# Front-end rework of the first convolution: column ranges, the high/low operand splits, engine assignment and the semaphores that gate the first taps

A Trainium2 kernel in raw Bass, reviewed for correctness before it was run.

## The reference

~~~python
import numpy as np
import jax
import jax.numpy as jnp
def _softmax(x, axis=-1):
    return jax.nn.softmax(x, axis=axis)
def _gelu(x):
    return jax.nn.gelu(x, approximate=True)
def _silu(x):
    return jax.nn.silu(x)
def _sigmoid(x):
    return jax.nn.sigmoid(x)
def _layernorm(x, axis=-1, eps=1e-05):
    m = jnp.mean(x, axis=axis, keepdims=True)
    v = jnp.var(x, axis=axis, keepdims=True)
    return (x - m) / jnp.sqrt(v + eps)
def _scatter_add(tgt, idx, src, axis=0):
    return tgt.at[idx].add(src)
def _segment_sum(src, seg, n):
    return jax.ops.segment_sum(src, seg, n)
kernel_name = 'mk_conv_preact_d2_conv_nchw256_r4_79ef8e'
def setup_inputs(seed: int=0):
    np.random.seed(seed)
    _w = jnp.asarray
    def _rec_inputs():
        import jax
        import jax.numpy as jnp
        _gk = jax.random.key(seed)
        x = 7.22e-05 + 1 * jax.random.normal(jax.random.fold_in(_gk, 1), (8, 64, 16, 16), jnp.float32)
        return x
    x = _rec_inputs()
    def _L0_conv_setup():
        import jax, jax.numpy as jnp
        import numpy as np
        N_, C_, H_, W_ = (8, 64, 16, 16)
        HEADS = 8
        KS = 3
        K2 = KS * KS
        OUT = 64
        HD = OUT // HEADS
        STRIDE = 1
        PAD = 1
        def _conv2d(x, w, b):
            out = jax.lax.conv_general_dilated(x, w, (STRIDE, STRIDE), [(PAD, PAD), (PAD, PAD)], dimension_numbers=('NCHW', 'OIHW', 'NCHW'))
            return out + b[None, :, None, None]
        key = jax.random.key(seed)
        ks = jax.random.split(key, 8)
        s = 0.05
        return {'input_features': jax.random.normal(ks[0], (N_, C_, H_, W_), jnp.float32), 'Wq': jax.random.normal(ks[1], (OUT, C_), jnp.float32) * s, 'Wk': jax.random.normal(ks[2], (OUT, C_), jnp.float32) * s, 'Wv': jax.random.normal(ks[3], (OUT, C_), jnp.float32) * s, 'off_w': jax.random.normal(ks[4], (HEADS * K2 * 2, C_, KS, KS), jnp.float32) * 0.01, 'off_b': jnp.zeros((HEADS * K2 * 2,), jnp.float32), 'attn_w': jax.random.normal(ks[5], (HEADS * K2, C_, KS, KS), jnp.float32) * 0.01, 'attn_b': jnp.zeros((HEADS * K2,), jnp.float32), 'Wo': jax.random.normal(ks[6], (OUT, OUT), jnp.float32) * s}
    _L0_conv_all = _L0_conv_setup()
    _L0_conv_in = {k: v for k, v in _L0_conv_all.items() if k in ('Wq', 'Wk', 'Wv', 'off_w', 'off_b', 'attn_w', 'attn_b', 'Wo')}
    del _L0_conv_all
    def _L1_conv_setup():
        import jax, jax.numpy as jnp
        import numpy as np
        from jax import lax
        EPS = 1e-05
        GROUPS = 32
        def conv2d(x, w, padding):
            return lax.conv_general_dilated(x, w, window_strides=(1, 1), padding=[(padding, padding), (padding, padding)], dimension_numbers=('NCHW', 'OIHW', 'NCHW'))
        def group_norm(x, gamma, beta):
            B, C, H, W = x.shape
            xg = x.reshape(B, GROUPS, C // GROUPS, H, W)
            mean = xg.mean(axis=(2, 3, 4), keepdims=True)
            var = xg.var(axis=(2, 3, 4), keepdims=True)
            xn = ((xg - mean) * lax.rsqrt(var + EPS)).reshape(B, C, H, W)
            return xn * gamma[None, :, None, None] + beta[None, :, None, None]
        def top_pool(x):
            return lax.cummax(x, axis=2, reverse=True)
        def left_pool(x):
            return lax.cummax(x, axis=3, reverse=True)
        key = jax.random.key(seed)
        ks = jax.random.split(key, 8)
        B, dim, H, W = (8, 64, 32, 32)
        cdim = 32
        s = lambda fan: 1.0 / np.sqrt(fan)
        return {'x': jax.random.normal(ks[0], (B, dim, H, W), jnp.float32), 'p1_w': jax.random.normal(ks[1], (cdim, dim, 3, 3), jnp.float32) * s(dim * 9), 'p1_b': jnp.zeros((cdim,), jnp.float32), 'p2_w': jax.random.normal(ks[2], (cdim, dim, 3, 3), jnp.float32) * s(dim * 9), 'p2_b': jnp.zeros((cdim,), jnp.float32), 'p_w': jax.random.normal(ks[3], (dim, cdim, 3, 3), jnp.float32) * s(cdim * 9), 'p_gn_g': jnp.ones((dim,), jnp.float32), 'p_gn_b': jnp.zeros((dim,), jnp.float32), 'c1_w': jax.random.normal(ks[4], (dim, dim, 1, 1), jnp.float32) * s(dim), 'gn1_g': jnp.ones((dim,), jnp.float32), 'gn1_b': jnp.zeros((dim,), jnp.float32), 'c2_w': jax.random.normal(ks[5], (dim, dim, 3, 3), jnp.float32) * s(dim * 9), 'c2_b': jnp.zeros((dim,), jnp.float32)}
    _L1_conv_all = _L1_conv_setup()
    _L1_conv_in = {k: v for k, v in _L1_conv_all.items() if k in ('p1_w', 'p1_b', 'p2_w', 'p2_b', 'p_w', 'p_gn_g', 'p_gn_b', 'c1_w', 'gn1_g', 'gn1_b', 'c2_w', 'c2_b')}
    del _L1_conv_all
    return {'x': x, 'L0_conv_Wq': _L0_conv_in['Wq'], 'L0_conv_Wk': _L0_conv_in['Wk'], 'L0_conv_Wv': _L0_conv_in['Wv'], 'L0_conv_off_w': _L0_conv_in['off_w'], 'L0_conv_off_b': _L0_conv_in['off_b'], 'L0_conv_attn_w': _L0_conv_in['attn_w'], 'L0_conv_attn_b': _L0_conv_in['attn_b'], 'L0_conv_Wo': _L0_conv_in['Wo'], 'L1_conv_p1_w': _L1_conv_in['p1_w'], 'L1_conv_p1_b': _L1_conv_in['p1_b'], 'L1_conv_p2_w': _L1_conv_in['p2_w'], 'L1_conv_p2_b': _L1_conv_in['p2_b'], 'L1_conv_p_w': _L1_conv_in['p_w'], 'L1_conv_p_gn_g': _L1_conv_in['p_gn_g'], 'L1_conv_p_gn_b': _L1_conv_in['p_gn_b'], 'L1_conv_c1_w': _L1_conv_in['c1_w'], 'L1_conv_gn1_g': _L1_conv_in['gn1_g'], 'L1_conv_gn1_b': _L1_conv_in['gn1_b'], 'L1_conv_c2_w': _L1_conv_in['c2_w'], 'L1_conv_c2_b': _L1_conv_in['c2_b']}
def reference(x, L0_conv_Wq, L0_conv_Wk, L0_conv_Wv, L0_conv_off_w, L0_conv_off_b, L0_conv_attn_w, L0_conv_attn_b, L0_conv_Wo, L1_conv_p1_w, L1_conv_p1_b, L1_conv_p2_w, L1_conv_p2_b, L1_conv_p_w, L1_conv_p_gn_g, L1_conv_p_gn_b, L1_conv_c1_w, L1_conv_gn1_g, L1_conv_gn1_b, L1_conv_c2_w, L1_conv_c2_b):
    import jax
    import jax.numpy as jnp
    def _L0_conv_ref(input_features, Wq, Wk, Wv, off_w, off_b, attn_w, attn_b, Wo):
        import jax, jax.numpy as jnp
        import numpy as np
        N_, C_, H_, W_ = (8, 64, 16, 16)
        HEADS = 8
        KS = 3
        K2 = KS * KS
        OUT = 64
        HD = OUT // HEADS
        STRIDE = 1
        PAD = 1
        def _conv2d(x, w, b):
            out = jax.lax.conv_general_dilated(x, w, (STRIDE, STRIDE), [(PAD, PAD), (PAD, PAD)], dimension_numbers=('NCHW', 'OIHW', 'NCHW'))
            return out + b[None, :, None, None]
        x = input_features
        N, C, H, W = x.shape
        q = jnp.einsum('oc,nchw->nohw', Wq, x)
        k = jnp.einsum('oc,nchw->nohw', Wk, x)
        v = jnp.einsum('oc,nchw->nohw', Wv, x)
        offsets = _conv2d(x, off_w, off_b)
        aw = jax.nn.sigmoid(_conv2d(x, attn_w, attn_b))
        Ho, Wo_sp = (offsets.shape[2], offsets.shape[3])
        gx_base = jnp.linspace(-1.0, 1.0, Wo_sp)
        gy_base = jnp.linspace(-1.0, 1.0, Ho)
        off = offsets.reshape(N, HEADS, K2, 2, Ho, Wo_sp)
        gx = gx_base[None, None, None, None, :] + off[:, :, :, 0] * (2.0 / W)
        gy = gy_base[None, None, None, :, None] + off[:, :, :, 1] * (2.0 / H)
        xp = (gx + 1.0) * 0.5 * (W - 1)
        yp = (gy + 1.0) * 0.5 * (H - 1)
        x0 = jnp.floor(xp).astype(jnp.int32)
        y0 = jnp.floor(yp).astype(jnp.int32)
        x1 = x0 + 1
        y1 = y0 + 1
        wx1 = xp - x0
        wx0 = 1.0 - wx1
        wy1 = yp - y0
        wy0 = 1.0 - wy1
        vf = v.reshape(N, HEADS, HD, H * W)
        def corner(yi, xi, wgt):
            valid = ((yi >= 0) & (yi < H) & (xi >= 0) & (xi < W)).astype(v.dtype)
            idx = (jnp.clip(yi, 0, H - 1) * W + jnp.clip(xi, 0, W - 1)).reshape(N, HEADS, -1)
            g = jnp.take_along_axis(vf, idx[:, :, None, :], axis=3)
            g = g.reshape(N, HEADS, HD, K2, Ho, Wo_sp)
            return g * (wgt * valid)[:, :, None]
        sampled = corner(y0, x0, wy0 * wx0) + corner(y0, x1, wy0 * wx1) + corner(y1, x0, wy1 * wx0) + corner(y1, x1, wy1 * wx1)
        awr = aw.reshape(N, HEADS, K2, Ho, Wo_sp)
        head_out = jnp.einsum('nhckxy,nhkxy->nhcxy', sampled, awr)
        combined = head_out.reshape(N, OUT, Ho, Wo_sp)
        return jnp.einsum('oc,nchw->nohw', Wo, combined)
    def _L1_conv_ref(x, p1_w, p1_b, p2_w, p2_b, p_w, p_gn_g, p_gn_b, c1_w, gn1_g, gn1_b, c2_w, c2_b):
        import jax, jax.numpy as jnp
        import numpy as np
        from jax import lax
        EPS = 1e-05
        GROUPS = 32
        def conv2d(x, w, padding):
            return lax.conv_general_dilated(x, w, window_strides=(1, 1), padding=[(padding, padding), (padding, padding)], dimension_numbers=('NCHW', 'OIHW', 'NCHW'))
        def group_norm(x, gamma, beta):
            B, C, H, W = x.shape
            xg = x.reshape(B, GROUPS, C // GROUPS, H, W)
            mean = xg.mean(axis=(2, 3, 4), keepdims=True)
            var = xg.var(axis=(2, 3, 4), keepdims=True)
            xn = ((xg - mean) * lax.rsqrt(var + EPS)).reshape(B, C, H, W)
            return xn * gamma[None, :, None, None] + beta[None, :, None, None]
        def top_pool(x):
            return lax.cummax(x, axis=2, reverse=True)
        def left_pool(x):
            return lax.cummax(x, axis=3, reverse=True)
        p1 = jax.nn.relu(conv2d(x, p1_w, 1) + p1_b[None, :, None, None])
        pool1 = top_pool(p1)
        p2 = jax.nn.relu(conv2d(x, p2_w, 1) + p2_b[None, :, None, None])
        pool2 = left_pool(p2)
        p_gn1 = group_norm(conv2d(pool1 + pool2, p_w, 1), p_gn_g, p_gn_b)
        gn1 = group_norm(conv2d(x, c1_w, 0), gn1_g, gn1_b)
        relu1 = jax.nn.relu(p_gn1 + gn1)
        out = jax.nn.relu(conv2d(relu1, c2_w, 1) + c2_b[None, :, None, None])
        return out
    def _gn(v, G=32, eps=1e-05):
        B_, C_, H_, W_ = v.shape
        g = v.reshape(B_, G, C_ // G, H_, W_)
        m = jnp.mean(g, axis=(2, 3, 4), keepdims=True)
        s = jnp.var(g, axis=(2, 3, 4), keepdims=True)
        return ((g - m) / jnp.sqrt(s + eps)).reshape(v.shape)
    def _ln_c(v, eps=1e-06):
        m = jnp.mean(v, axis=1, keepdims=True)
        s = jnp.var(v, axis=1, keepdims=True)
        return (v - m) / jnp.sqrt(s + eps)
    def _ln_t(v, eps=1e-05):
        m = jnp.mean(v, axis=-1, keepdims=True)
        s = jnp.var(v, axis=-1, keepdims=True)
        return (v - m) / jnp.sqrt(s + eps)
    def _to_tokens(v):
        B_, C_, H_, W_ = v.shape
        return v.reshape(B_, C_, H_ * W_).transpose(0, 2, 1)
    def _from_tokens(t, like):
        B_, C_, H_, W_ = like.shape
        return t.transpose(0, 2, 1).reshape(B_, C_, H_, W_)
    x = x + _L0_conv_ref(_gn(x), L0_conv_Wq, L0_conv_Wk, L0_conv_Wv, L0_conv_off_w, L0_conv_off_b, L0_conv_attn_w, L0_conv_attn_b, L0_conv_Wo)
    x = x + _L1_conv_ref(_gn(x), L1_conv_p1_w, L1_conv_p1_b, L1_conv_p2_w, L1_conv_p2_b, L1_conv_p_w, L1_conv_p_gn_g, L1_conv_p_gn_b, L1_conv_c1_w, L1_conv_gn1_g, L1_conv_gn1_b, L1_conv_c2_w, L1_conv_c2_b)
    return x
_drawn_inputs = setup_inputs
def setup_inputs(seed=0):
    import zlib
    import numpy as np
    out = dict(_drawn_inputs(seed))
    spreads = {'L0_conv_off_b': (0.0, 0.1),
     'L0_conv_attn_b': (0.0, 0.8),
     'L1_conv_p1_b': (0.0, 0.481),
     'L1_conv_p2_b': (0.0, 0.746),
     'L1_conv_p_gn_g': (1.0, 0.2),
     'L1_conv_p_gn_b': (0.0, 0.277),
     'L1_conv_gn1_g': (1.0, 0.2),
     'L1_conv_gn1_b': (0.0, 0.1),
     'L1_conv_c2_b': (0.0, 0.1)}
    factors = {'L0_conv_attn_w': 3.18}
    for name, (base, spread) in spreads.items():
        noise = np.random.default_rng([zlib.crc32(name.encode()), seed]).standard_normal(out[name].shape)
        drawn = base * np.exp(spread * noise) if base else spread * noise
        out[name] = jnp.asarray(drawn.astype(out[name].dtype))
    for name, factor in factors.items():
        out[name] = (out[name] * factor).astype(out[name].dtype)
    return out
~~~

## The kernel before

This version passed the check below.

Parts that the change does not touch are left out, as marked.

~~~python
from contextlib import ExitStack
import numpy as np
import concourse.bass as bass
from concourse import mybir
ALU = mybir.AluOpType
ACT = mybir.ActivationFunctionType
F32 = mybir.dt.float32
F32R = mybir.dt.float32r
I32 = mybir.dt.int32
AX_X = mybir.AxisListType.X
N, C, H, W = 8, 64, 16, 16
HEADS, KS = 8, 3
K2 = KS * KS
HD = C // HEADS
CD = 32
P = 128
HALF = N // 2
DUO = 2
HW = H * W
PW = W + 2
NCH = 3 * K2 * HEADS
KHW = K2 * HEADS * W
EPS = 1e-5
LO_ROW = 32
STEP = 0.5 * (W - 1) * (2.0 / W)
CHUNKS = ((0, 2), (2, 4), (6, 4), (10, 4), (14, 2))
NC = len(CHUNKS)
XM = 4
CKM = K2 * XM * HEADS
CXM = XM * HEADS
CVM = XM * C
CONV_BANKS = ((1,), (0, 1), (0, 1), (0, 1), (0,))
WIN = 2
ND = 2 * WIN + 1
PADX = W - 1
VW = W + 2 * PADX
FULL = 2 * (W - 1) + 1
DX = [1, 2, 2, 2, 1]
ROWS = (2, 1, 3, 0, 4)
CELL0 = {2: 0, 1: 5, 3: 10, 0: 15, 4: 18}
CELLS = 21
GROUPS = ((0, 8, 2), (8, 15, 3), (15, 18, 4))
OWN_ROW = 4
APPLY = (4, 2, 1, 3, 0)
RANGES = ((0, 5), (5, 9), (9, PW))
DVE_IMAGES = (N, N // 2, N // 2)
BEFORE = (0, 1, 2, 0, 0)
BETWEEN = (3, 2, 2, 0, 0)
WARM_LOAD, WARM_START, WARM_CHUNK = 11, 16, (0, 0, 0, 16, 10)
WARM_IN = (5, 4, 0)
PARTS = 3
G0, G_IN, G_C1, G_P, NORMS = 0, 1, 3, 5, 7
C_GB = 0
C_GD = C_GB + P
C_RAMP = C_GD + P
C_ID = C_RAMP + 2 * W - 1
NCONST = C_ID + P
def shape_constants():
    c = np.zeros((P, NCONST), np.float32)
    i = np.arange(P)
    c[i, C_ID + i] = 1
# ... lines 62 to 64 left out
    c[:, C_RAMP:C_RAMP + 2 * W - 1] = np.arange(1 - W, W)
    return c
def build(nc, x, consts, w_off, w_v, off_bias, w_o, w12, b12, wp, wc1, wc2, vecs, out):
    with ExitStack() as ctx:
        def sb(name, shape, dt=F32):
            return ctx.enter_context(nc.sbuf_tensor(name, shape, dt))
        def sem(name):
            return ctx.enter_context(nc.semaphore(name))
# ... lines 73 to 123 left out
        with ExitStack() as conv_scope:
            def conv_sb(name, shape, dt=F32R):
                return conv_scope.enter_context(nc.sbuf_tensor(name, shape, dt))
# ... lines 127 to 139 left out
        pre = comb_t[:, :, :].rearrange("p j q -> p (j q)").rearrange("p (n q) -> p n q", q=HW)
        g2 = sb("g2", [P, HALF, PW, PW])
        u_flat = u[:, :, :, :].rearrange("p k x h -> p (k x h)")
        res, x1_b = (u_flat[:, i * HALF * HW:(i + 1) * HALF * HW].rearrange("p (n q) -> p n q", q=HW)
                     for i in range(2))
        psum = ctx.enter_context(nc.psum_tensor("bank", [P, 8, 512], F32))
        bank = [psum[:, i, :] for i in range(8)]
        comb_bank, cell_bank, y0_banks = bank[4], bank[5], bank[6:8]
        ld_x = [sem(f"ld_x{i}") for i in range(2)]
        ld_gb = sem("ld_gb")
        ld_cst = sem("ld_cst")
        pow_warm = sem("pow_warm")
        ld_w0 = [sem(f"ld_w0_{i}") for i in range(4)]
        ld_w12, ld_wp, ld_vec, ld_c = sem("ld_w12"), sem("ld_wp"), sem("ld_vec"), sem("ld_c")
        zeroed = sem("zeroed")
        bias_zero = sem("bias_zero")
        v_zero = sem("v_zero")
        w_high = sem("w_high")
        w_pair_ready = sem("w_pair_ready")
        w_split = sem("w_split")
        g_high = sem("g_high")
        g_low = sem("g_low")
        g_copied = sem("g_copied")
        step = sem("step")
        stats_in = sem("stats_in")
        stats_ps = sem("stats_ps")
        var_ready = sem("var_ready")
        rstd_ready = sem("rstd_ready")
        norm_ready = sem("norm_ready")
        g_zero = sem("g_zero")
        g_ready = sem("g_ready")
        v_ps = sem("v_ps")
        v_ready = sem("v_ready")
        v_moved = [sem(f"v_moved{i}") for i in range(ND)]
        off_ps = sem("off_ps")
        u_ready = sem("u_ready")
# ... lines 176 to 220 left out
        v_dram = nc.dram_tensor("v_rows", [P + 2 * (H - 1) * N, W * C], F32, kind="Internal").ap()
# ... lines 222 to 224 left out
        lo, hi = slice(0, C), slice(C, P)
        def inner(tile, n0, n, part=slice(0, P)):
            return tile[part, n0:n0 + n, 1:H + 1, 1:W + 1]
        def rows_cols(ap):
# ... lines 229 to 247 left out
        def _(sp):
            for k in range(2):
                ns = slice(2 * k, 2 * k + 2)
                sp.dma_start(x_b[lo, ns, :], x_d[ns].rearrange("n c p -> c n p")).then_inc(ld_x[k], 16)
            sp.dma_start(cst[:, 0:C_RAMP], consts[:, 0:C_RAMP]).then_inc(ld_gb, 16)
            sp.dma_start(w_raw, w_off).then_inc(ld_w0[1], 16)
            sp.wait_ge(bias_zero, 1)
            for row in (0, LO_ROW):
                sp.dma_start(bias_s[row:row + 1, :], off_bias).then_inc(ld_w0[2], 16)
            for rows in (lo, hi):
                sp.dma_start(w_v_s[rows, :], w_v).then_inc(ld_w0[0], 16)
            sp.dma_start(w_o_s[:, :], w_o).then_inc(ld_w0[3], 16)
            sp.dma_start(cst[:, C_RAMP:], consts[:, C_RAMP:]).then_inc(ld_cst, 16)
            sp.dma_start(vec_s[:, :], vecs).then_inc(ld_vec, 16)
# ... lines 262 to 296 left out
            sp.wait_ge(stored, 2 * 16 * HALF)
        @block.gpsimd
        def _(pool):
            nc.gpsimd.memset(ones[:, :], 1.0).then_inc(zeroed, 1)
            nc.gpsimd.memset(bias_s[:, :], 0.0).then_inc(bias_zero, 1)
            nc.gpsimd.memset(half_pow[:, :], -0.5)
            nc.gpsimd.memset(g_pair[:, PW - 1, :, :].bitcast(F32), 0.0)
            nc.gpsimd.memset(ones_r[:, :].bitcast(F32), 1.0)
            nc.gpsimd.memset(w_v_pair[:, :].bitcast(F32), 0.0)
            nc.gpsimd.memset(w_pair[:, 1::2, :].bitcast(F32), 0.0).then_inc(zeroed, 1)
            nc.gpsimd.memset(v[:, :, :, :], 0.0).then_inc(v_zero, 1)
            pool.wait_ge(zeroed, 2)
            nc.gpsimd.tensor_tensor(pow_out[:, :], ones[:, :], half_pow[:, 0:1], ALU.pow).then_inc(pow_warm, 1)
            def rstd(s, cols):
                pool.wait_ge(var_ready, s + 1)
                nc.gpsimd.tensor_tensor(ab[:, s, 2, 0:cols], ab[:, s, 1, 0:cols], half_pow[:, 0:cols],
                                        ALU.pow).then_inc(rstd_ready, 1)
            rstd(G0, HALF)
            pool.wait_ge(rstd_ready, 1)
            pool.wait_ge(w_high, 3)
            row = slice(LO_ROW, LO_ROW + 1)
            nc.gpsimd.tensor_tensor(bias_r[row, :], bias_s[row, :], bias_r[row, :].bitcast(F32),
                                    ALU.subtract).then_inc(w_split, 1)
            pool.wait_ge(w_split, 2)
            nc.gpsimd.memset(wp_s[:, :, :, :], 0.0).then_inc(wp_zero, 1)
            pool.wait_ge(off_ps, NC)
            nc.gpsimd.memset(keep[:, :], 1.0).then_inc(keep_ready, 1)
            pool.wait_ge(keep_ready, 1)
            nc.gpsimd.memset(keep[:, :].rearrange("p (r i) -> p r i", i=W)[:, :, W - 1:W], 0.0)
            for padded in (g1, pooled, g2):
                last = nc.gpsimd.memset(padded[:, :, :, :], 0.0)
            last.then_inc(borders, 1)
            for s in range(G_IN, NORMS):
                rstd(s, DUO)
        def image_parts(n, r):
            rows, m = (lo, hi)[n // HALF], n % HALF
            xa, xb = max(RANGES[r][0], 1), min(RANGES[r][1], W + 1)
            return (g_t[:, xa:xb, 1:H + 1, n].rearrange("p x y -> p y x"),
                    rows_cols(x_b[rows, m, :])[:, :, xa - 1:xb - 1],
                    ab[rows, G0, 2, m:m + 1], ab[rows, G0, 3, m:m + 1])
        @block.scalar
        def _(act):
            for k in range(2):
                ns = slice(2 * k, 2 * k + 2)
                act.dma_start(x_b[hi, ns, :], x_d[HALF:N][ns].rearrange("n c p -> c n p")).then_inc(ld_x[k], 16)
            act.wait_ge(zeroed, 1)
            nc.scalar.activation(warm[:, :], ones[:, :], ACT.Sigmoid)
            act.wait_ge(ld_w0[1], 16)
            act.wait_ge(zeroed, 2)
            nc.scalar.activation(w_pair[hi, 0::2, :], w_raw[:, 1::KS, :], ACT.Copy).then_inc(w_high, 1)
            nc.scalar.activation(w_cross[lo, :, :], w_raw, ACT.Copy).then_inc(w_high, 1)
            def normalised(r):
                act.wait_ge(g_zero, 1)
                act.wait_ge(norm_ready, 1)
                for n in range(DVE_IMAGES[r], N):
                    to, image, scale, shift = image_parts(n, r)
                    nc.scalar.activation(to, image, ACT.Identity, bias=shift, scale=scale).then_inc(g_ready, 1)
            def copy_high(r):
                act.wait_ge(g_high, r + 1)
                xa, xb = RANGES[r]
                xl = max(xa, 1)
                nc.scalar.activation(g_pair[hi, xl - 1:xb - 1], g_pair[lo, xl:xb], ACT.Copy)
                nc.scalar.activation(g_cross[hi, xa:xb], g_pair[lo, xa:xb], ACT.Copy).then_inc(g_copied, 1)
            normalised(1)
            copy_high(0)
            act.wait_ge(ld_w0[2], 32)
            nc.scalar.activation(bias_r[:, :], bias_s[:, :], ACT.Copy).then_inc(w_high, 1)
            normalised(2)
            copy_high(1)
            def copy_values():
                act.wait_ge(v_zero, 1)
                act.wait_ge(v_ps, 1)
                for b in range(4):
                    last = nc.scalar.activation(v[:, WIN, WIN + 4 * b:WIN + 4 * (b + 1), :],
                                                bank[4 + b][:, :].rearrange("p (x q) -> p x q", q=P)[:, :, 0:C],
                                                ACT.Copy)
                last.then_inc(v_ready, 1)
            def copy_offsets(c):
                x0 = CHUNKS[c][0]
                act.wait_ge(off_ps, c + 1)
                if c == 0:
                    for j in range(2):
                        last = nc.scalar.activation(u[:, :, x0 + j, :],
                                                    bank[1 + j][:, j * NCH:(j + 1) * NCH].rearrange(
                                                        "p (k h) -> p k h", h=HEADS), ACT.Copy)
                for b, k in enumerate(CONV_BANKS[c] if c else ()):
                    xa = x0 + 2 * b
                    last = nc.scalar.activation(u[:, :, xa:xa + 2, :].rearrange("p k x h -> p x k h"),
                                                bank[k][:, 0:2 * NCH].rearrange("p (x k h) -> p x k h", x=2, h=HEADS),
                                                ACT.Copy)
                last.then_inc(u_ready, 1)
            def distances(c, d0, d1):
                x0, w = CHUNKS[c]
                ck = K2 * w * HEADS
                xs = slice(x0, x0 + w)
                act.wait_ge(u_ready, c + 1)
                if d0 == 0:
                    nc.scalar.activation(mod[:, :, xs, :], u[:, 2 * K2:, xs, :], ACT.Sigmoid).then_inc(mod_ready, 1)
                    if c >= 2:
                        act.wait_ge(hat_used, c - 1)
                for d in range(d0, d1):
                    nc.scalar.activation(
                        hat[:, c % 2, d, 0:2 * ck].rearrange("p (k x h) -> p k x h", x=w, h=HEADS),
                        u[:, 0:2 * K2, xs, :], ACT.Abs, bias=float(WIN - d), scale=STEP).then_inc(dist_done, 1)
            def hats(c):
                ck = K2 * CHUNKS[c][1] * HEADS
                act.wait_ge(dist_done, ND * (c + 1))
                nc.scalar.activation(beyond[:, 0:2 * ck], hat[:, c % 2, WIN, 0:2 * ck], ACT.Relu, bias=-float(WIN),
                                     accum_out=vfar_sum[:, c:c + 1]).then_inc(far_test, 1)
                act.wait_ge(far_test, c + 1)
                nc.scalar.activation(hat[:, c % 2, :, 0:2 * ck], hat[:, c % 2, :, 0:2 * ck], ACT.Relu, bias=1.0,
                                     scale=-1.0).then_inc(hat_ready, 1)
            def copy_sums(c, g):
                n, size, b0, bank_ps = cell_blocks(c, g)
                act.wait_ge(tap_ps, len(GROUPS) * c + g + 1)
                if c:
                    act.wait_ge(cell_ps, len(GROUPS) * (c - 1) + g + 1)
                nc.scalar.activation(cell_t[0:size, b0:b0 + n, :],
                                     bank_ps[0:size, 0:n * P].rearrange("p (b q) -> p b q", q=P),
                                     ACT.Copy).then_inc(cell_ts, 1)
            def evacuate(c):
                x0, w = CHUNKS[c]
                act.wait_ge(part_used, ND * (c + 1))
                nc.scalar.activation(comb_t[:, x0 // 2:(x0 + w) // 2, :],
                                     comb_bank[:, 0:w * C].rearrange("p (j q) -> p j q", q=P),
                                     ACT.Copy).then_inc(comb_ts, 1)
            copy_high(2)
            copy_offsets(0)
            distances(0, 0, ND)
            hats(0)
            copy_values()
            copy_offsets(1)
            distances(1, 0, 1)
            for c in range(NC):
                if c:
                    evacuate(c - 1)
                    if c + 1 < NC:
                        distances(c + 1, 0, 1)
                for g in range(len(GROUPS)):
                    copy_sums(c, g)
                    if c + 1 < NC:
                        distances(c + 1, g + 1, g + 2)
                if c + 1 < NC:
                    distances(c + 1, ND - 1, ND)
                    hats(c + 1)
                if c + 2 < NC:
                    copy_offsets(c + 2)
            evacuate(NC - 1)
            def branches(g):
                act.wait_ge(r12_ps, g + 1)
                both = pair_banks(R12_BANK[g])
                if g:
                    act.wait_ge(scanned, 1)
                nc.scalar.activation(r12[:, 1], both[hi], ACT.Relu, bias=b12_s[hi, 0:1]).then_inc(r12_ready, 1)
                if g:
                    act.wait_ge(scanned, 2)
                nc.scalar.activation(r12[:, 0].rearrange("p r (x y) -> p r y x", y=H),
                                     both[lo].rearrange("p r (y x) -> p r y x", x=W), ACT.Relu,
                                     bias=b12_s[lo, 0:1]).then_inc(r12_ready, 1)
            def affine_c(g):
                act.wait_ge(norm_ready, g + 2)
                for r in range(2):
                    last = nc.scalar.activation(c_aff[:, DUO * g + r, :], pair_banks(C1_BANK[g])[:, r],
# ... lines 460 to 462 left out
            def second_input(g):
                n = DUO * g
                act.wait_ge(pre_ready, n + 1)
                nc.scalar.activation(inner(g2, n, 1)[:, 0], rows_cols(pre[:, n, :]), ACT.Relu,
                                     bias=ab[:, G_P + g, 3, 0:1]).then_inc(g2_ready, 1)
            act.wait_ge(ld_vec, 32)
            act.wait_ge(x1_ready, 1)
            nc.scalar.activation(x1_b, x1[:, :, :], ACT.Identity, bias=vec_s[:, 4:5]).then_inc(x1_b_ready, 1)
            branches(0)
# ... lines 472 to 476 left out
            for n in range(1, HALF, 2):
                act.wait_ge(res_ready, n + 1)
                for half, rows in enumerate((lo, hi)):
                    act.dma_start(out_d[n, half], res[rows, n, :]).then_inc(stored, 16)
        @block.vector
        def _(ve):
            steps = [0]
            def tick(ins):
                steps[0] += 1
                ins.then_inc(step, 1)
                return steps[0]
            def link(ins):
                ve.wait_ge(step, tick(ins))
            def norm_stats(s, views, loads=()):
                cols = len(views)
# ... lines 492 to 499 left out
            def group_variance(s, cols=DUO):
# ... lines 501 to 505 left out
                nc.vector.scalar_tensor_tensor(ab[:, s, 1, 0:cols], means[:, 1], EPS, sq[:, s, 0:cols],
                                               ALU.add, ALU.add).then_inc(var_ready, 1)
                link(nc.vector.tensor_copy(ab[:, s, 0, 0:cols], means[:, 0]))
            def affine(s, cols, gamma=None, beta=None, extra=None):
                ve.wait_ge(rstd_ready, s + 1)
                scale, shift = ab[:, s, 2, 0:cols], ab[:, s, 3, 0:cols]
                if gamma is not None:
# ... lines 513 to 518 left out
            def far_displacements():
# ... lines 520 to 550 left out
                ROW, CELL = 5, 8
                per_row = ROW + FULL * CELL
                ve.wait_ge(part_used, ND * NC)
                first = run(0, [lambda: nc.vector.memset(vfar[:, :, :], 0.0),
                                lambda: nc.vector.memset(far_sum, 0.0)])
# ... lines 556 to 569 left out
                for par in range(2):
                    add_input(par, 0, CHUNKS[-1][0] // 2).then_inc(far_added, 1)
                ve.wait_ge(far_added, 2)
            def add_input(par, j0, j1):
                def columns(t):
                    return t[:, :, :].rearrange("p n (y j a) -> p a j y n", a=2, j=W // 2)[:, par, j0:j1]
                return nc.vector.tensor_tensor(columns(x1), y0_banks[par][:, :].rearrange(
                    "p (j y n) -> p j y n", y=H, n=HALF)[:, j0:j1], columns(x_b), ALU.add)
            def residual(c):
                x0, w = CHUNKS[c]
                ve.wait_ge(y0_ps, c + 1)
                for par in range(2):
                    last = add_input(par, x0 // 2, (x0 + w) // 2)
                return last
            nc.vector.memset(g_t[:, :, :, :], 0.0).then_inc(g_zero, 1)
            norm_stats(G0, [x_b[:, n, :] for n in range(HALF)], ld_x)
            group_variance(G0, HALF)
            ve.wait_ge(ld_w0[1], 16)
            ve.wait_ge(zeroed, 2)
            for kx, single in ((0, 0), (2, 1)):
                nc.vector.tensor_copy(w_pair[lo, single::2, :], w_raw[:, kx::KS, :]).then_inc(w_pair_ready, 1)
            affine(G0, HALF)
            ve.wait_ge(norm_ready, 1)
            ve.wait_ge(g_zero, 1)
            from_act, from_dve = 0, 0
            for r, (xa, xb) in enumerate(RANGES):
                for n in range(DVE_IMAGES[r]):
                    to, image, scale, shift = image_parts(n, r)
                    from_dve = tick(nc.vector.tensor_scalar(to, image, scale, shift, ALU.mult, ALU.add))
                from_act += N - DVE_IMAGES[r]
                ve.wait_ge(step, from_dve)
                if from_act:
                    ve.wait_ge(g_ready, from_act)
                nc.vector.tensor_copy(g_pair[lo, xa:xb], g_t[:, xa:xb]).then_inc(g_high, 1)
                ve.wait_ge(g_high, r + 1)
                nc.vector.tensor_tensor(g_cross[lo, xa:xb], g_t[:, xa:xb], g_pair[lo, xa:xb].bitcast(F32),
                                        ALU.subtract).then_inc(g_low, 1)
                if r == 0:
                    ve.wait_ge(w_high, 2)
                    nc.vector.tensor_tensor(w_cross[hi, :, :], w_raw, w_cross[lo, :, :].bitcast(F32),
                                            ALU.subtract).then_inc(w_split, 1)
            ve.wait_ge(ld_w0[0], 32)
            nc.vector.tensor_copy(w_v_pair[lo, :], w_v_s[lo, :])
            link(nc.vector.tensor_copy(w_v_cross[:, :], w_v_s[:, :]))
            nc.vector.tensor_tensor(w_v_cross[hi, :], w_v_s[hi, :], w_v_cross[hi, :].bitcast(F32),
                                    ALU.subtract).then_inc(w_pair_ready, 1)
            applied = [0]
            def chunk(c):
                x0, w = CHUNKS[c]
                cx = w * HEADS
                ck = K2 * cx
                cv = w * C
                def product(i):
                    nd, d0, q0 = 2 * DX[i] + 1, WIN - DX[i], CELL0[i]
                    return nc.vector.tensor_tensor(
                        prod[:, 0:K2 * CELLS * cx].rearrange("p (k q s) -> p q k s", k=K2, s=cx)[:, q0:q0 + nd],
                        hat[:, c % 2, d0:d0 + nd, 0:ck].rearrange("p d (k s) -> p d k s", s=cx),
                        wy[:, i:i + 1, 0:ck].rearrange("p d (k s) -> p d k s", s=cx).to_broadcast([P, nd, K2, cx]),
                        ALU.mult)
                def apply(i):
                    nd = 2 * DX[i] + 1
# ... lines 631 to 639 left out
                    if i == OWN_ROW:
                        ve.wait_ge(step, own_sum)
                        weights = cell[:, 0:nd, 0:cx]
                    else:
                        last_group = CELL0[i] >= GROUPS[-1][0]
                        ve.wait_ge(cell_ps, len(GROUPS) * c + (3 if last_group else 2))
                        weights = cells_ps(c, i).rearrange("p (d q) -> p d q", d=nd)
                    xa = x0 + WIN - DX[i]
                    v0 = v[:, i, xa:xa + w, :]
                    moved = bass.AP(v0.tensor, v0.offset, [v0.ap[0], [C, nd], [HD, cx], [1, HD]])
                    nc.vector.tensor_tensor(part[:, n % PARTS, 0:nd, 0:cv].rearrange("p d (q e) -> p d q e", e=HD),
                                            moved, weights.unsqueeze(3).to_broadcast([P, nd, cx, HD]),
                                            ALU.mult).then_inc(part_ready, 1)
                ve.wait_ge(hat_ready, c + 1)
                ve.wait_ge(mod_ready, c + 1)
                if c:
                    ve.wait_ge(step, last_made[0])
                made_wy = tick(nc.vector.tensor_tensor(
                    wy[:, :, 0:ck].rearrange("p d (k q) -> p d k q", k=K2),
# ... lines 659 to 661 left out
                nc.vector.tensor_tensor_reduce(out=edge[:, 0:ck], in0=hat[:, c % 2, WIN, 0:ck],
                                               in1=hat[:, c % 2, WIN, ck:2 * ck], scale=1.0, scalar=2.0,
                                               op0=ALU.add, op1=ALU.min, accum_out=vmin[:, c:c + 1])
                ve.wait_ge(step, made_wy)
                for i in ROWS[:-1]:
                    product(i).then_inc(prod_ready, 1)
# ... lines 668 to 700 left out
            def first_input(g):
                s = G_IN + g
                ve.wait_ge(rstd_ready, s + 1)
                for j in range(DUO):
                    n = DUO * g + j
                    nc.vector.tensor_scalar(inner(g1, n, 1)[:, 0], rows_cols(x1[:, n, :]), ab[:, s, 0, j:j + 1],
                                            ab[:, s, 2, j:j + 1], ALU.subtract, ALU.mult).then_inc(g1_ready, 1)
            ve.wait_ge(x1_ready, 1)
            x1_stats(0)
# ... lines 710 to 715 left out
            ve.wait_ge(ld_vec, 32)
            nc.vector.tensor_scalar(neg_b[:, :], vec_s[:, 4:5], -1.0, None, ALU.mult).then_inc(neg_ready, 1)
            def c1_stats(g):
                ve.wait_ge(c_ps, g + 1)
# ... lines 720 to 723 left out
            def pools(g):
                for k, b in enumerate((1, 0)):
                    ve.wait_ge(r12_ready, 2 * g + k + 1)
                    nc.vector.tensor_tensor_scan(reverse(maxima[:, b].rearrange("p r q -> p (r q)")),
                                                 reverse(keep[:, :]),
                                                 reverse(r12[:, b].rearrange("p r q -> p (r q)")), 0.0,
                                                 ALU.mult, ALU.max).then_inc(scanned, 1)
                ve.wait_ge(scanned, 2 * (g + 1))
                for r, rows in enumerate((lo, hi)):
                    nc.vector.tensor_tensor(pooled[rows, g, 1:H + 1, 1:W + 1],
                                            maxima[:, 0, r].rearrange("p (x y) -> p y x", y=H),
                                            rows_cols(maxima[:, 1, r]), ALU.add).then_inc(pooled_ready, 1)
            def p_stats(g):
                ve.wait_ge(p_ps, g + 1)
# ... lines 738 to 740 left out
            def both_branches(g):
# ... lines 742 to 745 left out
                for r in range(2):
                    nc.vector.scalar_tensor_tensor(pre[:, DUO * g + r, :], pair_banks(P_BANK[g])[:, r],
                                                   ab[:, s, 2, r:r + 1], c_aff[:, DUO * g + r, :], ALU.mult,
                                                   ALU.add).then_inc(pre_ready, 1)
                n = DUO * g + 1
                ve.wait_ge(pre_ready, n + 1)
                nc.vector.tensor_scalar(inner(g2, n, 1)[:, 0], rows_cols(pre[:, n, :]), ab[:, s, 3, 1:2], 0.0,
                                        ALU.add, ALU.max).then_inc(g2_half, 1)
            def results(g):
                ve.wait_ge(o_ps, g + 1)
                for k in range(DUO):
                    n = DUO * g + k
                    nc.vector.scalar_tensor_tensor(res[:, n, :], pair_banks(OUT_BANK[g])[:, k], neg_b[:, 0:1],
                                                   x1_b[:, n, :], ALU.max, ALU.add).then_inc(res_ready, 1)
            c1_stats(0)
            pools(0)
# ... lines 762 to 778 left out
        def _(pe):
# ... lines 780 to 785 left out
                nc.tensor.matmul(stat[:, 2 * cols:3 * cols], cst[:, C_GD:C_GD + P], mv[:, s, 0:cols, 0], start=True,
                                 stop=True).then_inc(stats_ps, 1)
            def keep_warm(n, ps):
                for _ in range(n):
                    nc.tensor.matmul(ps.rearrange("p (a q) -> p a q", q=P), ones_r[:, :],
                                     ones_r[:, :].unsqueeze(1).to_broadcast([P, 4, P]), start=True, stop=True)
            pe.wait_ge(zeroed, 2)
            keep_warm(WARM_LOAD, bank[0][:, :])
            pe.wait_ge(ld_gb, 16)
            group_mean(G0, HALF)
            keep_warm(WARM_START, bank[0][:, :])
            def values():
                pe.wait_ge(w_pair_ready, 3)
                for ready in (g_low, g_copied):
                    pe.wait_ge(ready, len(RANGES))
                for x in range(W):
                    for src, w in ((g_pair, w_v_pair), (g_cross, w_v_cross)):
                        last = nc.tensor.matmul(bank[4 + x // 4][:, (x % 4) * P:(x % 4 + 1) * P].rearrange(
                            "p (a c) -> p a c", c=C), src[:, x + 1, 1:H + 1, :].rearrange("p y n -> p (y n)"),
                            w[:, :].unsqueeze(1).to_broadcast([P, 2, C]), start=(src is g_pair),
                            stop=(src is g_cross))
                last.then_inc(v_ps, 1)
            def column_ps(c, j):
                if c == 0:
                    return bank[1 + j][:, j * NCH:(j + 1) * NCH]
                return bank[CONV_BANKS[c][j // 2]][:, (j % 2) * NCH:(j % 2 + 1) * NCH]
            def pair_taps(c, j):
                x = CHUNKS[c][0] + j
                if j == 0:
                    last_column = min(sum(CHUNKS[c]) + 2, PW - 1)
                    ranges = 1 + sum(xb <= last_column for _, xb in RANGES)
                    for ready in (g_low, g_copied):
                        pe.wait_ge(ready, ranges)
                if c and j == (2 if c == 1 else 0):
                    pe.wait_ge(u_ready, c)
                for t in range(2 * KS):
                    ky, single = t // 2, t % 2
                    nc.tensor.matmul(column_ps(c, j), g_pair[:, x + 2 * single, ky:ky + H, :].rearrange("p y n -> p (y n)"),
                                     w_pair[:, t, :], start=(t == 0), stop=False)
            def cross_taps(c, j):
                x = CHUNKS[c][0] + j
                for t in range(K2):
                    ky, kx = t // KS, t % KS
                    nc.tensor.matmul(column_ps(c, j), g_cross[:, x + kx, ky:ky + H, :].rearrange("p y n -> p (y n)"),
                                     w_cross[:, t, :], start=False, stop=False)
                last = nc.tensor.matmul(column_ps(c, j), ones_r[:, :], bias_r[:, :], start=False, stop=True)
                if j == CHUNKS[c][1] - 1:
                    last.then_inc(off_ps, 1)
            def conv_column(c, j):
                pair_taps(c, j)
                cross_taps(c, j)
            def tap_sum(c, g):
                q0, _, rows = GROUPS[g]
                n, size, _, out_ps = cell_blocks(c, g)
                cx = CHUNKS[c][1] * HEADS
                pe.wait_ge(prod_ready, (len(ROWS) - 1) * c + rows)
                for b in range(n):
                    for t in range(K2):
                        at = (t * CELLS + q0) * cx + b * size
                        last = nc.tensor.matmul(out_ps[0:size, b * P:(b + 1) * P], prod[:, at:at + size], ident,
                                                start=(b == 0 and t == 0), stop=(b == n - 1 and t == K2 - 1),
                                                is_transpose=True)
                last.then_inc(tap_ps, 1)
            def cells_back(c, g):
                q0, q1, _ = GROUPS[g]
                n, size, b0, _ = cell_blocks(c, g)
                cx = CHUNKS[c][1] * HEADS
                pe.wait_ge(cell_ts, len(GROUPS) * c + g + 1)
                out_ps = cells_ps(c, 0) if g == len(GROUPS) - 1 else cell_bank[:, q0 * cx:q1 * cx]
                for b in range(n):
# ... lines 856 to 858 left out
            def row_sum(c, m):
# ... lines 860 to 863 left out
                for d in range(nd):
                    for j in range(w // 2):
                        last = nc.tensor.matmul(comb_bank[:, j * P:(j + 1) * P], part[:, n % PARTS, d, j * P:(j + 1) * P], ident,
                                                start=(m == 0 and d == 0 and j == 0),
                                                stop=(m == ND - 1 and d == nd - 1 and j == w // 2 - 1),
                                                is_transpose=True)
                last.then_inc(part_used, 1)
            def project(out_banks, src, j0, j1, done):
                for par in range(2):
                    rows = slice(par * C, (par + 1) * C)
                    for half in range(2):
                        last = nc.tensor.matmul(
                            out_banks[par][half * C:(half + 1) * C, j0 * C:j1 * C], w_o_s[rows, :],
                            src[rows, j0:j1, :].rearrange("p j (y n) -> p j y n", n=N)[
                                :, :, :, half * HALF:(half + 1) * HALF], start=True, stop=True)
                last.then_inc(done, 1)
            def y0(c):
                x0, w = CHUNKS[c]
                pe.wait_ge(comb_ts, c + 1)
                project(y0_banks, comb_t, x0 // 2, (x0 + w) // 2, y0_ps)
            pe.wait_ge(w_high, 2)
            pe.wait_ge(w_pair_ready, 2)
            pe.wait_ge(ld_cst, 16)
            for j in range(CHUNKS[0][1]):
                pair_taps(0, j)
            pe.wait_ge(w_high, 3)
            pe.wait_ge(w_split, 2)
            for j in range(CHUNKS[0][1]):
                cross_taps(0, j)
            conv_column(1, 0)
            conv_column(1, 1)
            values()
            conv_column(1, 2)
            conv_column(1, 3)
            pe.wait_ge(v_ready, 1)
            pe.wait_ge(ld_w0[3], 16)
            pending = [(c, j) for c in range(2, NC) for j in range(CHUNKS[c][1])]
            for c in range(NC):
                for k in range(BEFORE[c]):
                    conv_column(*pending.pop(0))
                if WARM_CHUNK[c]:
                    pe.wait_ge(u_ready, NC)
                    keep_warm(WARM_CHUNK[c], bank[0][:, :])
                tap_sum(c, 0)
                tap_sum(c, 1)
# ... lines 909 to 939 left out
            keep_warm(WARM_IN[2], bank[0][:, :])
            def image(ap):
                return ap.rearrange("p (y x) -> p y x", x=W)
            def window(tile, rows, n, t):
# ... lines 944 to 998 left out
_LAYOUT = ("x", "consts", "w_off", "w_v", "off_bias", "w_o", "w12", "b12", "wp", "wc1", "wc2", "vecs")
def kernel(**inputs):
# ... lines 1001 to 1027 left out
    for name in _LAYOUT:
        t = _np.ascontiguousarray(arrays[name])
        feed[f"in_{name}"] = t
        args.append(nc.dram_tensor(f"in_{name}", t.shape, _mybir.dt.from_np(t.dtype), kind="ExternalInput").ap())
    args.append(nc.dram_tensor("out_0", (N, C, H, W), F32, kind="ExternalOutput").ap())
# ... lines 1033 to 1035 left out
~~~

## The change

The change shortens the path from the first group norm to the first offset convolution. The scalar engine prepares the paired weights and the bias, and copies the high halves directly from the normalised image `g_t` without waiting for the vector engine's rounded copy. The vector engine takes the bias residual and moves the value-weight split ahead of the affine step. Waits on the tensor engine become per column and per operand, with new semaphores, so pair taps can start before the cross operands and low weights are finished.

~~~diff
--- before.py
+++ after.py
@@ -41,13 +41,14 @@
 CELLS = 21
 GROUPS = ((0, 8, 2), (8, 15, 3), (15, 18, 4))
 OWN_ROW = 4
 APPLY = (4, 2, 1, 3, 0)
-RANGES = ((0, 5), (5, 9), (9, PW))
-DVE_IMAGES = (N, N // 2, N // 2)
+RANGES = ((0, 5), (5, 10), (10, PW))
+DVE_IMAGES = (N, N // 2, N)
+LOW_TAPS = (0, 5, K2)
 BEFORE = (0, 1, 2, 0, 0)
 BETWEEN = (3, 2, 2, 0, 0)
-WARM_LOAD, WARM_START, WARM_CHUNK = 11, 16, (0, 0, 0, 16, 10)
+WARM_LOAD, WARM_START, WARM_CHUNK = 11, 26, (0, 0, 0, 16, 10)
 WARM_IN = (5, 4, 0)
 PARTS = 3
 G0, G_IN, G_C1, G_P, NORMS = 0, 1, 3, 5, 7
 C_GB = 0
@@ -156,8 +157,13 @@
         v_zero = sem("v_zero")
         w_high = sem("w_high")
         w_pair_ready = sem("w_pair_ready")
         w_split = sem("w_split")
+        bias_high = sem("bias_high")
+        bias_low = sem("bias_low")
+        g_normed = sem("g_normed")
+        g_shifted = sem("g_shifted")
+        w_v_ready = sem("w_v_ready")
         g_high = sem("g_high")
         g_low = sem("g_low")
         g_copied = sem("g_copied")
         step = sem("step")
@@ -311,14 +317,9 @@
                 pool.wait_ge(var_ready, s + 1)
                 nc.gpsimd.tensor_tensor(ab[:, s, 2, 0:cols], ab[:, s, 1, 0:cols], half_pow[:, 0:cols],
                                         ALU.pow).then_inc(rstd_ready, 1)
             rstd(G0, HALF)
-            pool.wait_ge(rstd_ready, 1)
-            pool.wait_ge(w_high, 3)
-            row = slice(LO_ROW, LO_ROW + 1)
-            nc.gpsimd.tensor_tensor(bias_r[row, :], bias_s[row, :], bias_r[row, :].bitcast(F32),
-                                    ALU.subtract).then_inc(w_split, 1)
-            pool.wait_ge(w_split, 2)
+            pool.wait_ge(g_low, len(RANGES))
             nc.gpsimd.memset(wp_s[:, :, :, :], 0.0).then_inc(wp_zero, 1)
             pool.wait_ge(off_ps, NC)
             nc.gpsimd.memset(keep[:, :], 1.0).then_inc(keep_ready, 1)
             pool.wait_ge(keep_ready, 1)
@@ -340,29 +341,34 @@
                 ns = slice(2 * k, 2 * k + 2)
                 act.dma_start(x_b[hi, ns, :], x_d[HALF:N][ns].rearrange("n c p -> c n p")).then_inc(ld_x[k], 16)
             act.wait_ge(zeroed, 1)
             nc.scalar.activation(warm[:, :], ones[:, :], ACT.Sigmoid)
+            act.wait_ge(ld_w0[2], 32)
+            nc.scalar.activation(bias_r[:, :], bias_s[:, :], ACT.Copy).then_inc(bias_high, 1)
             act.wait_ge(ld_w0[1], 16)
             act.wait_ge(zeroed, 2)
-            nc.scalar.activation(w_pair[hi, 0::2, :], w_raw[:, 1::KS, :], ACT.Copy).then_inc(w_high, 1)
+            nc.scalar.activation(w_pair[hi, 0::2, :], w_raw[:, 1::KS, :], ACT.Copy).then_inc(w_pair_ready, 1)
+            nc.scalar.activation(w_pair[lo, :, :].rearrange("p (y s) q -> p y s q", s=2),
+                                 w_raw.rearrange("p (y x) q -> p y x q", x=KS)[:, :, 0::2, :],
+                                 ACT.Copy).then_inc(w_pair_ready, 1)
             nc.scalar.activation(w_cross[lo, :, :], w_raw, ACT.Copy).then_inc(w_high, 1)
             def normalised(r):
                 act.wait_ge(g_zero, 1)
                 act.wait_ge(norm_ready, 1)
                 for n in range(DVE_IMAGES[r], N):
                     to, image, scale, shift = image_parts(n, r)
                     nc.scalar.activation(to, image, ACT.Identity, bias=shift, scale=scale).then_inc(g_ready, 1)
             def copy_high(r):
-                act.wait_ge(g_high, r + 1)
+                act.wait_ge(g_normed, r + 1)
+                from_act = sum(N - n for n in DVE_IMAGES[0:r + 1])
+                if from_act:
+                    act.wait_ge(g_ready, from_act)
                 xa, xb = RANGES[r]
                 xl = max(xa, 1)
-                nc.scalar.activation(g_pair[hi, xl - 1:xb - 1], g_pair[lo, xl:xb], ACT.Copy)
-                nc.scalar.activation(g_cross[hi, xa:xb], g_pair[lo, xa:xb], ACT.Copy).then_inc(g_copied, 1)
+                nc.scalar.activation(g_pair[hi, xl - 1:xb - 1], g_t[:, xl:xb], ACT.Copy).then_inc(g_shifted, 1)
+                nc.scalar.activation(g_cross[hi, xa:xb], g_t[:, xa:xb], ACT.Copy).then_inc(g_copied, 1)
+            copy_high(0)
             normalised(1)
-            copy_high(0)
-            act.wait_ge(ld_w0[2], 32)
-            nc.scalar.activation(bias_r[:, :], bias_s[:, :], ACT.Copy).then_inc(w_high, 1)
-            normalised(2)
             copy_high(1)
             def copy_values():
                 act.wait_ge(v_zero, 1)
                 act.wait_ge(v_ps, 1)
@@ -419,11 +425,12 @@
                 act.wait_ge(part_used, ND * (c + 1))
                 nc.scalar.activation(comb_t[:, x0 // 2:(x0 + w) // 2, :],
                                      comb_bank[:, 0:w * C].rearrange("p (j q) -> p j q", q=P),
                                      ACT.Copy).then_inc(comb_ts, 1)
+            copy_offsets(0)
+            distances(0, 0, 2)
             copy_high(2)
-            copy_offsets(0)
-            distances(0, 0, ND)
+            distances(0, 2, ND)
             hats(0)
             copy_values()
             copy_offsets(1)
             distances(1, 0, 1)
@@ -583,37 +590,40 @@
                 return last
             nc.vector.memset(g_t[:, :, :, :], 0.0).then_inc(g_zero, 1)
             norm_stats(G0, [x_b[:, n, :] for n in range(HALF)], ld_x)
             group_variance(G0, HALF)
-            ve.wait_ge(ld_w0[1], 16)
+            row = slice(LO_ROW, LO_ROW + 1)
+            ve.wait_ge(bias_high, 1)
+            nc.vector.tensor_tensor(bias_r[row, :], bias_s[row, :], bias_r[row, :].bitcast(F32),
+                                    ALU.subtract).then_inc(bias_low, 1)
+            ve.wait_ge(ld_w0[0], 32)
             ve.wait_ge(zeroed, 2)
-            for kx, single in ((0, 0), (2, 1)):
-                nc.vector.tensor_copy(w_pair[lo, single::2, :], w_raw[:, kx::KS, :]).then_inc(w_pair_ready, 1)
+            nc.vector.tensor_copy(w_v_pair[lo, :], w_v_s[lo, :])
+            link(nc.vector.tensor_copy(w_v_cross[:, :], w_v_s[:, :]))
+            nc.vector.tensor_tensor(w_v_cross[hi, :], w_v_s[hi, :], w_v_cross[hi, :].bitcast(F32),
+                                    ALU.subtract).then_inc(w_v_ready, 1)
             affine(G0, HALF)
             ve.wait_ge(norm_ready, 1)
             ve.wait_ge(g_zero, 1)
-            from_act, from_dve = 0, 0
+            from_act = 0
             for r, (xa, xb) in enumerate(RANGES):
                 for n in range(DVE_IMAGES[r]):
                     to, image, scale, shift = image_parts(n, r)
-                    from_dve = tick(nc.vector.tensor_scalar(to, image, scale, shift, ALU.mult, ALU.add))
+                    last = nc.vector.tensor_scalar(to, image, scale, shift, ALU.mult, ALU.add)
+                last.then_inc(g_normed, 1)
                 from_act += N - DVE_IMAGES[r]
-                ve.wait_ge(step, from_dve)
+                ve.wait_ge(g_normed, r + 1)
                 if from_act:
                     ve.wait_ge(g_ready, from_act)
                 nc.vector.tensor_copy(g_pair[lo, xa:xb], g_t[:, xa:xb]).then_inc(g_high, 1)
                 ve.wait_ge(g_high, r + 1)
                 nc.vector.tensor_tensor(g_cross[lo, xa:xb], g_t[:, xa:xb], g_pair[lo, xa:xb].bitcast(F32),
                                         ALU.subtract).then_inc(g_low, 1)
                 if r == 0:
-                    ve.wait_ge(w_high, 2)
-                    nc.vector.tensor_tensor(w_cross[hi, :, :], w_raw, w_cross[lo, :, :].bitcast(F32),
-                                            ALU.subtract).then_inc(w_split, 1)
-            ve.wait_ge(ld_w0[0], 32)
-            nc.vector.tensor_copy(w_v_pair[lo, :], w_v_s[lo, :])
-            link(nc.vector.tensor_copy(w_v_cross[:, :], w_v_s[:, :]))
-            nc.vector.tensor_tensor(w_v_cross[hi, :], w_v_s[hi, :], w_v_cross[hi, :].bitcast(F32),
-                                    ALU.subtract).then_inc(w_pair_ready, 1)
+                    ve.wait_ge(w_high, 1)
+                    for t0, t1 in zip(LOW_TAPS, LOW_TAPS[1:]):
+                        nc.vector.tensor_tensor(w_cross[hi, t0:t1, :], w_raw[:, t0:t1, :],
+                                                w_cross[lo, t0:t1, :].bitcast(F32), ALU.subtract).then_inc(w_split, 1)
             applied = [0]
             def chunk(c):
                 x0, w = CHUNKS[c]
                 cx = w * HEADS
@@ -794,10 +804,10 @@
             pe.wait_ge(ld_gb, 16)
             group_mean(G0, HALF)
             keep_warm(WARM_START, bank[0][:, :])
             def values():
-                pe.wait_ge(w_pair_ready, 3)
-                for ready in (g_low, g_copied):
+                pe.wait_ge(w_v_ready, 1)
+                for ready in (g_low, g_copied, g_shifted):
                     pe.wait_ge(ready, len(RANGES))
                 for x in range(W):
                     for src, w in ((g_pair, w_v_pair), (g_cross, w_v_cross)):
                         last = nc.tensor.matmul(bank[4 + x // 4][:, (x % 4) * P:(x % 4 + 1) * P].rearrange(
@@ -808,27 +818,32 @@
             def column_ps(c, j):
                 if c == 0:
                     return bank[1 + j][:, j * NCH:(j + 1) * NCH]
                 return bank[CONV_BANKS[c][j // 2]][:, (j % 2) * NCH:(j % 2 + 1) * NCH]
+            def ranges_for(x):
+                return 1 + sum(xb <= min(x + KS, PW - 1) for _, xb in RANGES)
             def pair_taps(c, j):
                 x = CHUNKS[c][0] + j
-                if j == 0:
-                    last_column = min(sum(CHUNKS[c]) + 2, PW - 1)
-                    ranges = 1 + sum(xb <= last_column for _, xb in RANGES)
-                    for ready in (g_low, g_copied):
-                        pe.wait_ge(ready, ranges)
+                for ready in (g_high, g_shifted):
+                    pe.wait_ge(ready, ranges_for(x))
                 if c and j == (2 if c == 1 else 0):
                     pe.wait_ge(u_ready, c)
                 for t in range(2 * KS):
                     ky, single = t // 2, t % 2
                     nc.tensor.matmul(column_ps(c, j), g_pair[:, x + 2 * single, ky:ky + H, :].rearrange("p y n -> p (y n)"),
                                      w_pair[:, t, :], start=(t == 0), stop=False)
             def cross_taps(c, j):
                 x = CHUNKS[c][0] + j
+                for ready in (g_low, g_copied):
+                    pe.wait_ge(ready, ranges_for(x))
                 for t in range(K2):
                     ky, kx = t // KS, t % KS
+                    if c == 0 and t in LOW_TAPS:
+                        pe.wait_ge(w_split, LOW_TAPS.index(t) + 1)
                     nc.tensor.matmul(column_ps(c, j), g_cross[:, x + kx, ky:ky + H, :].rearrange("p y n -> p (y n)"),
                                      w_cross[:, t, :], start=False, stop=False)
+                if c == 0:
+                    pe.wait_ge(bias_low, 1)
                 last = nc.tensor.matmul(column_ps(c, j), ones_r[:, :], bias_r[:, :], start=False, stop=True)
                 if j == CHUNKS[c][1] - 1:
                     last.then_inc(off_ps, 1)
             def conv_column(c, j):
@@ -880,15 +895,12 @@
             def y0(c):
                 x0, w = CHUNKS[c]
                 pe.wait_ge(comb_ts, c + 1)
                 project(y0_banks, comb_t, x0 // 2, (x0 + w) // 2, y0_ps)
-            pe.wait_ge(w_high, 2)
             pe.wait_ge(w_pair_ready, 2)
             pe.wait_ge(ld_cst, 16)
             for j in range(CHUNKS[0][1]):
                 pair_taps(0, j)
-            pe.wait_ge(w_high, 3)
-            pe.wait_ge(w_split, 2)
             for j in range(CHUNKS[0][1]):
                 cross_taps(0, j)
             conv_column(1, 0)
             conv_column(1, 1)
~~~

## The check

The check is the build for the chip, then a run in the instruction-level simulator with its race detector on. The run must end, and the outputs must be finite and agree with the reference within bounds. The ways it can end:

A. it passes
B. a data race: two accesses to the same memory (SBUF, PSUM or DRAM) that nothing orders, a PSUM bank conflict among them
C. a semaphore race: a wait that different increments can meet, or an increment or clear that is not ordered with a wait and can change what the wait sees
D. deadlock or hang: instructions wait on each other for ever, whether the build finds the cycle, the simulator stops, or the run times out
E. NaN or inf turns up in an output or on the way
F. wrong values: finite, but they differ from the reference by more than the check allows
G. a read of memory that was never written or still holds another tile's data, or an access out of bounds
H. the build refuses the kernel: no space, an operand or instruction that the hardware rules do not allow, or a check of the builder such as low-precision accumulation
I. the chip stops the program with an error

## The review, before the run

**Semaphore counts**
- `w_high` now gets one increment (`w_cross[lo]`), and its visible waiter asks for 1. The old waits for 2 and 3 on PE and Pool are gone.
- `w_pair_ready` gets two increments, both from ACT, and PE waits for 2. The value weights moved to `w_v_ready`, count 1, wait 1.
- `w_split` gets two, both from DVE: `zip(LOW_TAPS, LOW_TAPS[1:])` gives (0,5) and (5,9). `cross_taps` for chunk 0 waits 1 at t=0 and 2 at t=5, matching the taps then read.
- `g_normed`, `g_high`, `g_low`, `g_shifted` and `g_copied` each get one per range, three in all, and no wait exceeds 3.
- `g_ready` gets 4, only from `normalised(1)`. The DVE totals over ranges are 0, 4, 4, and `copy_high` computes the same sums.
- `dist_done` for chunk 0 is 2+3=5=`ND`.
- Every changed semaphore is incremented only by compute instructions of one engine, so no wait can be met by the wrong mix.

**Column ranges**
- Pair taps at x read `g_pair` indices x and x+2. The hi half at x+2 holds column x+3. `ranges_for` counts ranges up to `min(x + KS, PW - 1)`.
- x=1 gives column 4, one range; hi index 3 is written in range 0 (indices 0..3).
- x=2 gives column 5, two ranges.
- x=6 gives column 9, two ranges; hi index 8 is the last one range 1 writes.
- x=7 gives three ranges. x=15 reads hi index 17, the Pool border memset, covered by `zeroed`.
- `g_cross` needs only x+2, so its wait is conservative. Later writes of both halves touch disjoint columns.

**`g_t`, with ACT as a new reader**
- `copy_high` waits `g_normed` r+1, and `g_ready` for ACT's own images. The zero border was set by DVE earlier, and DVE waited `g_zero`.
- Only the last `tensor_scalar` of a range increments, but DVE completes in order. `copy_values` already relied on that pattern on ACT.
- Later reuse of this storage is the delicate point, since the allocations are hidden. ACT's `u`, `mod` and `hat` writes cannot alias it: the old code wrote them with no order against DVE's last `g_t` subtraction. Chunk writes on DVE follow `hat_ready`, which follows `copy_high(2)` on ACT. Pool's late memsets follow `off_ps` = `NC`, which implies `g_copied` 3.

**Staging buffers**
- Pool's `wp_s` memset now waits `g_low` 3. By DVE order that is after both `w_split` increments and the bias subtraction. It is also after `w_high`, hence after every ACT read of `w_raw`. It is at least as strong as the old wait.
- `bias_r`: ACT writes it after `ld_w0[2]` 32, then `bias_high`. DVE rewrites row 32, then `bias_low`, and PE waits before each chunk 0 bias matmul. `w_cross[lo]` reaches PE transitively through `w_split`.

**Deadlock**
- ACT now runs `copy_offsets(0)` before `copy_high(2)`. `off_ps` 1 needs only x=0 and 1: range 1, `w_split` 2 and `bias_low`, besides the waits that PE passes before chunk 0. None needs range 2 or 3.
- `values()` needs range 3, but PE has already issued chunk 0, so ACT can proceed to it.
- In the front end DVE waits on ACT for `bias_high`, `w_high` and `g_ready`, all earlier in ACT's stream than anything that waits on range 3.

**PSUM**
- Bank assignment is unchanged. The ten extra warm matmuls write bank 0 at the same place as before.
- Chunk 0's two open groups stay in banks 1 and 2. That matters because the Trainium skill's "PSUM — Partial Sum Buffer" page says a starting matmul clears written-bits over a whole bank per quadrant.

**Shapes and numerics**
- `w_pair[lo]` viewed as (y s) takes kx 0 and 2, the same mapping as the old two copies. It has three free dimensions, as `copy_offsets` already uses.
- ACT now rounds `g_t` to F32R instead of copying DVE's rounded value. ACT already rounded `w_cross[lo]` from F32, so any mismatch is at rounding size.

**Least trust:** the unshown SP lines. If one waits on `w_high` above 1 or `w_pair_ready` above 2, it hangs. Hidden storage sharing comes second.

A 86%, B 5%, C 2%, D 3%, E 0.5%, F 1.5%, G 0.5%, H 1%, I 0.5%.

Forecast: A.

## The result

The version passed the check. It also gave the right result on a Trainium2 chip.

## Which parts matter

Each of these was run through the same check:

- the change without its part at lines 315 to 364 (from `pool.wait_ge(rstd_ready, 1)`) of the kernel before: deadlocked ("DeadlockException: Deadlock detected! / simulate(): machine quiescent with 25 timeline(s) still parked — deadlock: /   core 0 I-142: parked on SemWait { wait: SyncWait { sync_type: semaphore, id: 116, ant_name: Some("w_high"), wait_mode: sem_ge_imm, wait_value: Some(3), wait_reg: None }, receive_overhead_ns: 35 }")
- the change without its part at lines 423 to 590 (from `copy_high(2)`) of the kernel before: failed with a data race ("RaceCondition: Single-core race (core 0) / WRITE(w_pair) without proper synchronization with prior op WRITE(w_pair) which is Activation instruction #6, but this WRITE is only synchronized with Activation instructions through #0. / Prior Instruction I-172 : ACT Activation out=[dt.float32r@w_pair_set:[[1296, 64], [1, 1296]]] in=[dt.float32@prod_set:[[6048, 64], [648, 3], [432, 2], [1, 216]], 0, 1, 0] func=ActivationFunctionType.Copy  update:S[w_pair_ready]++1")
- the change without its part at lines 594 to 615 (from `from_act, from_dve = 0, 0`) of the kernel before: deadlocked ("DeadlockException: Deadlock detected! / simulate(): machine quiescent with 36 timeline(s) still parked — deadlock: /   core 0 I-141: parked on SemWait { wait: SyncWait { sync_type: semaphore, id: 125, ant_name: Some("g_low"), wait_mode: sem_ge_imm, wait_value: Some(3), wait_reg: None }, receive_overhead_ns: 35 }")

## Why

**What the pass rests on.** The version passed the check and gave the right result on a Trainium2 chip. The three runs with a part left out show that none of these three parts can be left out alone: they exchange semaphores across engines.

**Weights in `w_pair`.** ACT now writes all of `w_pair[lo]` and the even slots of `w_pair[hi]`. Both writes follow `act.wait_ge(zeroed, 2)`, hence Pool's memset of `w_pair[:, 1::2, :]`. PE reads after `pe.wait_ge(w_pair_ready, 2)`.

The run with the old lines 423 to 590 brought back DVE's loop over `w_pair[lo, single::2, :]`. Two engines then wrote the same half, and the tool reported `WRITE(w_pair) without proper synchronization with prior op WRITE(w_pair)`. So the deletion on DVE has to go with the addition on ACT. The pattern printed there steps 648, 432 and 1 in `w_raw`. That is 3 × 216 per ky and 2 × 216 between kx 0 and kx 2, which are the taps wanted.

**`bias_high` before the affine step.** On DVE, `ve.wait_ge(bias_high, 1)` stands before `affine(G0, HALF)`. On ACT, the copy that increments it stands before `copy_high(0)` and `normalised(1)`.

With the old Pool and ACT parts, no one increments `bias_high`. DVE stops before `affine`. ACT's `normalised(1)` then waits for `norm_ready`, and the old bias copy, the third `w_high` increment, stands behind it. The printed wait for `w_high` 3 is the one on Pool, since the change removed PE's.

**`g_t` read by ACT.** `copy_high(r)` waits `g_normed` r + 1 and ACT's own `g_ready` total: 0, 4, 4. `last.then_inc(g_normed, 1)` marks only the last of 8, 4 and 8 DVE writes, which suffices because DVE works in order. A zero at the second or third place of `DVE_IMAGES` would leave `last` at the previous range's instruction, which already carries its `g_normed` increment (not run).

With the old DVE loop, no one increments `g_normed`, so ACT stops in `copy_high(0)`. DVE's first trip, after one `g_low`, waits for `w_high` 2, while ACT has only one increment. Pool is then parked on `g_low` 3. PE cannot be that waiter: it stops earlier, on `g_shifted`.

**ACT's new order.** ACT runs `copy_offsets(0)`, `distances(0, 0, 2)`, then `copy_high(2)`. PE runs chunk 0 before `values()`, the first place that needs all three ranges. `ranges_for(0)` and `ranges_for(1)` test 3 and 4 against `xb` 5 and give 1, so `off_ps` 1 never needs `copy_high(2)`. A chunk 0 column that needed three ranges would close a cycle: ACT waits for `off_ps`, PE for `g_shifted` 3 (not run).

**Column gates.** The upper half of `g_pair` is shifted by one, so the pair tap at x + 2 also reads padded column x + 3, there against the zero weights of `w_pair[hi, 1::2]`; hence `x + KS`. At x = 2 this gives 5 and two ranges. With `x + 2` it would give one, and PE could read hi index 4 before `copy_high(1)` writes it (not run).

**Low weights and bias.** `w_split` rises once for taps 0 to 4 and once for 5 to 8. PE waits 1 at t = 0 and 2 at t = 5, and `bias_low` before the bias matmul.

**Border column.** DVE keeps `ve.wait_ge(zeroed, 2)`, which also orders Pool's memset of column `PW - 1` before DVE's write to `g_pair[lo]`.

**Not settled.** The runs remove whole parts, so no single new wait is shown to be needed. Whether `wp_s` shares storage, and so how much of the wait on `g_low` 3 it needs, is not shown. How ACT's F32R rounding compares bit for bit with DVE's is not shown either; the outputs stayed within bounds.

## On a chip

A chip run gave the right result, so what stays open is timing that varies from run to run and hazards the simulator may not model. The Trainium skill's "VectorE: DVE Perf Modes" page says that a VectorE instruction with two SBUF inputs in different quadrants can hang together with a later one; the bias subtraction moved to DVE takes both inputs at `LO_ROW` = 32, so by the code it is not such an instruction. Nothing shown says whether the simulator checks that rule.

## The review in hindsight

The forecast was right. Two steps decided it: counting each changed semaphore's increments per engine, and working `ranges_for` out column by column. With these the review showed that `copy_offsets(0)` cannot depend on `copy_high(2)`, and that DVE's waits on ACT in this front end are for increments that stand earlier in ACT's stream than anything that waits on the third range. The two runs that deadlocked broke such pairings: `bias_high` in one, `w_high` and `g_normed` in the other.

Two small flaws are real. The review uses "range 1" both as a count ("needs only x=0 and 1: range 1") and as an index ("the last one range 1 writes"), which makes the deadlock argument harder to check.

It also checked the increments of `w_pair_ready` and the mapping of `w_pair[lo]`, but did not say what orders ACT's write after Pool's memset of the odd slots. The line is `act.wait_ge(zeroed, 2)`. The run that raced did so on a write against a write in that same tensor, so the place deserved its own line.

## What to carry to other kernels

When work moves from one engine to another, check three things together: that the old writer is gone, that the new one increments what the readers now wait for, and that no old count is still waited for. In the runs above, keeping an old writer gave a write-against-write race, and mixing old and new parts gave deadlocks: new waits whose increment was missing (`bias_high`, `g_normed`) and an old count that the new code no longer reaches (`w_high` 2). The wait printed in a deadlock may be a bystander: with the old DVE loop it was `g_low` on Pool, while the counts that could not be met were `w_high` 2 and `g_normed` 1.
